# A change to a kernel

A Trainium2 kernel in Tile for eight cores. Each change is traced through the code before it is run; then its result is given, and at the end why.

## The inputs

From the reference program:

~~~python
kernel_name = 'mk_seq_postln_d2_jaxref_r8_f10104'
~~~

The reference program's inputs, by name, type and shape, before any split over the cores:

~~~text
L0_attn_hidden_states: bfloat16 [2, 1024, 256]
L0_attn_Wqkv_w: bfloat16 [4096, 256]
L0_attn_Wqkv_b: bfloat16 [4096]
L0_attn_lambda_q1: bfloat16 [128]
L0_attn_lambda_k1: bfloat16 [128]
L0_attn_lambda_q2: bfloat16 [128]
L0_attn_lambda_k2: bfloat16 [128]
L0_attn_subln_w: bfloat16 [256]
L0_attn_out_w: bfloat16 [256, 2048]
L0_attn_out_b: bfloat16 [256]
L0_ffn_W1: bfloat16 [1024, 256]
L0_ffn_W2: bfloat16 [256, 1024]
L0_ffn_W3: bfloat16 [1024, 256]
L1_attn_Wq: bfloat16 [256, 256]
L1_attn_bq: bfloat16 [256]
L1_attn_Wk: bfloat16 [256, 256]
L1_attn_bk: bfloat16 [256]
L1_attn_Wv: bfloat16 [256, 256]
L1_attn_bv: bfloat16 [256]
L1_attn_Wo: bfloat16 [256, 256]
L1_attn_bo: bfloat16 [256]
L1_ffn_w12: bfloat16 [8, 256, 256]
L1_ffn_w3: bfloat16 [8, 256, 128]
L1_ffn_router_w: bfloat16 [8, 256]
L1_ffn_expert_bias: bfloat16 [8]
L1_ffn_sw1: bfloat16 [1024, 256]
L1_ffn_sw2: bfloat16 [1024, 256]
L1_ffn_sw3: bfloat16 [256, 1024]
~~~

## The kernel

This version passes the check below. Parts that the changes do not touch are left out, as marked.

~~~python
import math
import numpy as np
import concourse.bass as bass
from concourse import mybir
from concourse.libnrt import (
    PhysicalAddress,
    get_dma_mask_from_physical,
    logical_to_physical_core_id,
)
BF = mybir.dt.bfloat16
HF = mybir.dt.float16
F32 = mybir.dt.float32
# ... lines 13 to 15 left out
POOL = mybir.EngineType.Pool
# ... lines 17 to 55 left out
def kernel(tc, ins, outs):
# ... lines 57 to 90 left out
        for ht in range(4):
# ... lines 92 to 106 left out
    with ExitStack() as es:
        wp = es.enter_context(tc.sbuf_pool(name="wp", bufs=1))
        sm = es.enter_context(tc.sbuf_pool(name="sm", bufs=3))
        wk = es.enter_context(tc.sbuf_pool(name="wk", bufs=2))
        l0_stack = ExitStack()
        l0 = l0_stack.enter_context(tc.sbuf_pool(name="l0", bufs=1))
        l0_psum = ExitStack()
        pS = es.enter_context(tc.psum_pool(name="pS", bufs=2))
        pO = l0_psum.enter_context(tc.psum_pool(name="pO", bufs=3))
        pX = l0_psum.enter_context(tc.psum_pool(name="pX", bufs=1))
        def S_tile():
            return pS.tile([128, 2, 512], F32, name="ps_s", tag="s")
# ... lines 119 to 125 stand in the diff
        wkT = l0.tile([128, 2, 256], BF, name="wkT")
        wqT = l0.tile([128, 2, 512], BF, name="wqT")
        wvT = l0.tile([128, 2, 256], BF, name="wvT")
        outwT = l0.tile([128, 4, 256], BF, name="outwT")
        w1T = wp.tile([128, 2, 1024], BF, name="w1T")
        w3T = wp.tile([128, 2, 1024], BF, name="w3T")
        w2T = l0.tile([128, 8, 256], BF, name="w2T")
        sw1T = wp.tile([128, 2, 1024], BF, name="sw1T")
        sw2T = wp.tile([128, 2, 1024], BF, name="sw2T")
        sw3T = wp.tile([128, 8, 256], BF, name="sw3T")
        w12T = wp.tile([128, 2, 2048], BF, name="w12T")
        we3T = wp.tile([128, 1, 2048], BF, name="we3T")
# ... lines 138 to 161 left out
        ident, m0, hadt = (ct[:, 128 * i : 128 * i + 128] for i in range(3))
# ... lines 163 to 172 left out
        outb = wp.tile([128, 256], BF, name="outb")
        G(out=outb[:], in_=ins["L0_attn_out_b"][:].partition_broadcast(128))
        cl = wp.tile([128, 384 + 1024 + 12], HF, name="cl")
        G(out=cl[:], in_=d_late[:, :])
        cd = wp.tile([128, 1376], HF, name="cd")
        G(cd[:], d_dyn[bass.ds(g_po * 128, 128), :])
        wqr = wp.tile([128, 2, 256], BF, name="wqr")
        wkr = wp.tile([128, 2, 256], BF, name="wkr")
        wvr = wp.tile([128, 2, 256], BF, name="wvr")
        wor = wp.tile([128, 2, 256], BF, name="wor")
        for f, t_, n in ((G, wqr, "Wq"), (G, wkr, "Wk"), (D, wvr, "Wv"), (D, wor, "Wo")):
            f(out=t_[:], in_=ins["L1_attn_" + n][:, :].rearrange("(a p) n -> p a n", p=128))
        bqk = wp.tile([128, 6], BF, name="bqk")
        for i, n in enumerate(("bq", "bk", "bv")):
            D(out=bqk[:, 2 * i : 2 * i + 2], in_=ins["L1_attn_" + n][:].rearrange("(a p) -> p a", p=128))
        bo = wp.tile([128, 256], BF, name="bo")
        D(out=bo[:], in_=ins["L1_attn_bo"][:].partition_broadcast(128))
        rwT = wp.tile([128, 2, 8], BF, name="rwT")
        for a in range(2):
# ... lines 192 to 201 stand in the diff
        nhalf = wp.tile([128, 1], F32, name="nhalf")
        nc.vector.memset(nhalf[:], -0.5)
        epst = wp.tile([128, 1], F32, name="epst")
# ... lines 205 to 207 left out
        def rsqrt_eps(var, eps, mul=1.0):
            v = sm.tile([128, 1], F32, name="rs_v")
            nc.vector.tensor_scalar(out=v[:], in0=var, scalar1=16.0 * mul, scalar2=16.0 * eps, op0=ALU.mult, op1=ALU.add)
            v4 = sm.tile([128, 1], F32, name="rs_v4")
            nc.vector.tensor_scalar(out=v4[:], in0=var, scalar1=4.0 * mul, scalar2=4.0 * eps, op0=ALU.mult, op1=ALU.add)
# ... lines 213 to 216 left out
            nc.vector.tensor_scalar(out=y[:].bitcast(I32), in0=y[:].bitcast(I32), scalar1=0x5F3759E0, scalar2=None, op0=ALU.add)
            for w in (v, v4):
                q = sm.tile([128, 1], F32, name="rs_q")
                nc.vector.scalar_tensor_tensor(out=q[:], in0=y[:], scalar=w[:], in1=y[:], op0=ALU.mult, op1=ALU.mult)
# ... lines 221 to 224 left out
        def layernorm(dst, ps, mul=1.0, on_pool=True):
            st = sm.tile([128, 6], F32, name="ln_st")
            nc.vector.bn_stats(out=st[:], in_=ps)
            mv = sm.tile([128, 2], F32, name="ln_mv")
            nc.vector.bn_aggr(out=mv[:], in_=st[:])
            eps = EPS / mul**2
            if on_pool:
                v = sm.tile([128, 1], F32, name="ln_v")
                nc.vector.tensor_scalar(out=v[:], in0=mv[:, 1:2], scalar1=eps, scalar2=None, op0=ALU.add)
                rs = sm.tile([128, 1], F32, name="ln_rs")
                nc.gpsimd.tensor_tensor(out=rs[:], in0=v[:], in1=nhalf[:], op=ALU.pow)
            else:
                rs = rsqrt_eps(mv[:, 1:2], eps)
            nc.vector.tensor_scalar(out=dst, in0=ps, scalar1=mv[:, 0:1], scalar2=rs[:], op0=ALU.subtract, op1=ALU.mult)
        def transposed(src, dst):
            tp = pool["x"].tile([128, 2, 128], HF, name="tp", tag="x")
# ... lines 241 to 260 stand in the diff
        qkvbf = wp.tile([128, 6], F32, name="qkvbf")
        nc.vector.tensor_copy(qkvbf[:], qkvb[:])
        qT = [l0.tile([128, 4, 512], BF, name=f"qT{t}") for t in range(2)]
        kT = [l0.tile([128, 2, 512], BF, name=f"kT{t}") for t in range(2)]
        va = [l0.tile([128, 4, 258], BF, name=f"va{t}") for t in range(2)]
        for t in range(2):
            nc.vector.memset(va[t][:, :, 256:258], 1.0)
        def evac(dst, src, bcol, on_act):
            if on_act:
                nc.scalar.activation(dst, src, AF.Identity, bias=qkvbf[:, bcol : bcol + 1])
            else:
                nc.vector.tensor_scalar(out=dst, in0=src, scalar1=qkvbf[:, bcol : bcol + 1], scalar2=None, op0=ALU.add)
        def proj_k(qb):
            ps = S_tile()
# ... lines 275 to 280 stand in the diff
            ps = S_tile()
            for m in range(2):
                h = 2 * hp + m
                for a in range(2):
                    nc.tensor.matmul(
                        ps[:, m, :],
                        lhsT=wqT[:, a, 128 * h : 128 * h + 128],
                        rhs=xT[qb][:, a, :].rearrange("p (i j c) -> p i c j", i=4, c=4),
# ... lines 289 to 303 stand in the diff
                    in1=vb[:].unsqueeze(1).broadcast_to([128, 2, 256]),
                    op=ALU.add,
# ... lines 306 to 313 stand in the diff
                ps = S_tile()
                for m in range(2):
                    nc.tensor.matmul(
                        ps[:, m, c0:512],
                        lhsT=kT[kt // 4][:, m, 128 * (kt % 4) : 128 * (kt % 4) + 128],
                        rhs=qT[qb][:, 2 * hp + m, c0:512],
                        start=True,
# ... lines 321 to 326 stand in the diff
                        in0=pt[:, :, c0 : c0 + 128],
                        in1=m0.unsqueeze(1).broadcast_to([128, 2, 128]),
                        op=ALU.mult,
                    )
# ... lines 331 to 338 stand in the diff
                om = O_tile()
                o.append(om)
                for kt in range(i + 1):
                    nc.tensor.matmul(
                        om[:, 0:257],
                        lhsT=pts[qb, hp, kt][:, m, col : col + 128],
                        rhs=va[kt // 4][:, kt % 4, 0:257],
                        start=kt == 0,
                        stop=kt == i,
                    )
                nc.vector.reciprocal(rlall[:, i, hp, m : m + 1], om[:, 256:257])
                if m == 1:
                    t2 = sm.tile([128, 256], F32, name="t2")
# ... lines 352 to 360 stand in the diff
            rr = sm.tile([128, 1], F32, name="rr")
            if i >= 4 and hp:
                rr = rsqrt_eps(ss[:], EPS, 1.0 / 256)
            else:
                lg = sm.tile([128, 1], F32, name="lg")
# ... lines 366 to 386 stand in the diff
        cur = bA
        steps = []
        for st, h in enumerate((1, 2, 4)):
            sv = (w2T, bA, bB)[st][:].rearrange("p (n two h) d -> p n two h d", two=2, h=h)
            dv = (bA, bB, bA)[st][:].rearrange("p (n two h) d -> p n two h d", two=2, h=h)
            for n in range(8 // (2 * h)):
                for j in range(h):
                    for o_, op in ((0, ALU.add), (1, ALU.subtract)):
                        steps.append((dv[:, n, o_, j], sv[:, n, 0, j], sv[:, n, 1, j], op))
        def butterfly(n):
            for o_, a_, b_, op in steps[:n]:
                nc.gpsimd.tensor_tensor(out=o_, in0=a_, in1=b_, op=op)
            del steps[:n]
        def fold_w2(a):
            ps = O_tile()
            nc.tensor.matmul(ps[:], lhsT=hadt, rhs=cur[:, 2 * a : 2 * a + 2, :], start=True, stop=True)
            nc.scalar.activation(w2h[:, 2 * a : 2 * a + 2, :], ps[:].rearrange("p (a b) -> p a b", a=2), AF.Copy, scale=1.0 / 64)
        def enter():
            for n_, t_ in enumerate((xT[0], xT[1], wkT, wqT, wvT, outwT, w1T, w3T, w2T, sw1T, sw2T, sw3T, w12T, we3T)):
                nc.gpsimd.tensor_copy(r1[0][0:1, 0, n_ : n_ + 1], t_[0:1, 0, 0:1])
            return es.enter_context(
                tc.collective(replica_groups=GROUPS, shared_outs=[r1[0][:], r1[1][:], G2[0][:], G2[1][:], ev[0][:], ev[1][:]], sems=6)
            )
        def group_send(make):
            for arm in tc.SwitchCoreId([POOL], n=128):
                me = arm.logical % 8
                b0 = me - me % 4
                tg = _rank_targets(arm, range(b0, b0 + 4), 4)
                for pieces in make(me % 4):
                    cc.remote_dma_fused([_transfer(pa, m, sem.sem, src(r % 4), dst) for r, pa, m in tg for sem, src, dst in [pieces]])
        def send_partial(i):
            def make(me):
                yield (
                    cc.sems[i // 4],
                    lambda r: snd[32 * r : 32 * r + 32, i, :],
                    r1[i // 4][32 * (i % 4) : 32 * (i % 4) + 32, me, :],
                )
            group_send(make)
        qkb = wp.tile([128, 2, 4], F32, name="qkb")
# ... lines 426 to 432 stand in the diff
                nc.vector.tensor_copy(qkb[:, :, par::2], ps[:].rearrange("p (n a) -> p n a", n=2))
                pw = O_tile()
                nc.tensor.matmul(pw[:], lhsT=cl[:, 128 + 128 * par : 256 + 128 * par], rhs=wor[:], start=True, stop=True)
                nc.vector.tensor_copy(wop[:, par::2, :], pw[:].rearrange("p (a n) -> p a n", a=2))
            nc.vector.tensor_scalar(out=qkb[:, 0, :], in0=qkb[:, 0, :], scalar1=0.25, scalar2=None, op0=ALU.mult)
            for ht in range(4):
                nc.gpsimd.tensor_scalar(out=qcb[:, ht, :], in0=cd[:, 256 * ht : 256 * ht + 256], scalar1=qkb[:, 0, ht : ht + 1], scalar2=None, op0=ALU.add)
            bvr = wp.tile([128, 2, 128], BF, name="bvr")
            nc.vector.tensor_copy(bvr[:], bqk[:, 4:6].unsqueeze(2).broadcast_to([128, 2, 128]))
            pb = pool["x"].tile([128, 256], F32, name="ps_bv", tag="x")
            for a in range(2):
                nc.tensor.matmul(pb[:], lhsT=bvr[:, a, :], rhs=wor[:, a, :], start=a == 0, stop=a == 1)
            nc.vector.tensor_tensor(out=bvob[:], in0=pb[:], in1=bo[:], op=ALU.add)
        wqp = wp.tile([128, 2, 16, 32], BF, name="wqp")
        wkp = wp.tile([128, 2, 16, 32], BF, name="wkp")
        xob = wp.tile([128, 2, 256], HF, name="xob")
        lself = wp.tile([128, 128], F32, name="lself")
        hmf = wp.tile([128, 12], F32, name="hmf")
        kc = cl[:, 384:1408]
        P_ = nc.gpsimd
        prep = []
        for t_, s_ in ((wqp, wqr), (wkp, wkr)):
            for a in range(2):
                prep.append((P_.memset, t_[:, a], 0.0))
                prep.append((P_.tensor_copy, t_[:, a, :, 0:16], s_[:, a, :].rearrange("p (h d) -> p h d", d=16)))
        prep.append((P_.tensor_copy, lself[:], cl[:, 0:128]))
# ... lines 459 to 464 stand in the diff
            del prep[:n]
        def lambdas():
            lp = wp.tile([128, 2], F32, name="lp")
            lv = lamt[:].rearrange("p (a b) -> p a b", b=2)
            nc.gpsimd.tensor_tensor(out=lp[:].unsqueeze(2), in0=lv[:, :, 0:1], in1=lv[:, :, 1:2], op=ALU.mult)
# ... lines 470 to 472 left out
            nc.scalar.activation(le[:], lps[:], AF.Exp)
            nc.gpsimd.tensor_scalar(out=nlam[:], in0=le[:, 0:1], scalar1=le[:, 1:2], scalar2=LAMBDA_INIT, op0=ALU.subtract, op1=ALU.add)
            subs = wp.tile([128, 2], F32, name="subs")
            nc.gpsimd.tensor_scalar(out=subs[:], in0=subw[:], scalar1=1.0 - LAMBDA_INIT, scalar2=None, op0=ALU.mult)
            for c in range(4):
                nc.gpsimd.tensor_scalar(out=owT[:, c, :], in0=outwT[:, c, :], scalar1=subs[:, c % 2 : c % 2 + 1], scalar2=None, op0=ALU.mult)
        last = {}
        x2b = [None, None]
        x2T = [None, None]
        def ffn_round(h_out, gw, uw, xin, cw=None):
            ps = S_tile()
            for n, w in ((0, gw), (1, uw)):
                for j in range(4):
                    for a in range(2):
# ... lines 487 to 526 stand in the diff
            def make(me):
# ... lines 528 to 651 stand in the diff
        def l1_q(t):
            ps = pool["x"].tile([128, 512], F32, name="ps_q", tag="x")
            for ht in range(4):
                for a in range(2):
# ... lines 656 to 661 stand in the diff
            )
            for hr in range(4):
                nc.vector.tensor_scalar(out=q2m[t][:, hr], in0=q2[:], scalar1=hmf[:, hr : hr + 1], scalar2=None, op0=ALU.mult)
        def l1_kv(t):
            G3 = l1.tile([128, 2, 512], HF, name="G3", bufs=2)
            for a in range(2):
                (nc.vector.tensor_copy if a else nc.gpsimd.tensor_copy)(
# ... lines 669 to 687 stand in the diff
                    nc.scalar.copy(dst, src)
        starts = (0, 128, 224, 288)
        mk1 = cd[:, 1024:1344]
        onT = [[l1.tile([128, 2, 128], HF, name=f"onT{t}{g}") for g in range(2)] for t in range(2)]
        rcall = [l1.tile([128, 4, 128], F32, name=f"rcall{t}") for t in range(2)]
        def masked(dst, n):
            m = mk1 if n == 1 else mk1.unsqueeze(1).broadcast_to([128, n, 320])
            nc.vector.tensor_tensor(out=dst, in0=dst, in1=m, op=ALU.mult)
        def l1_score(ps, t, kh, h, base):
            ht, hr = divmod(h, 4)
            for kk in range(4):
                lo = 32 * kk if kh == t else 0
                c0 = base + (starts[kk] if kh == t else 128 * kk)
                nc.tensor.matmul(
                    ps[:, c0 : c0 + 128 - lo], lhsT=k1[kh][:, ht, 128 * kk : 128 * kk + 128], rhs=q2m[t][:, hr, ht, lo:128], start=True, stop=kh != t or h >= STEEP
                )
                if kh == t and h < STEEP:
                    nc.tensor.matmul(ps[:, c0 : c0 + 32], lhsT=ident, rhs=cd[:, 1344:1376], start=False, stop=True)
        def l1_pv(ot, t, kh, h, pt, base, first, last):
            hr = h % 4
            for kk in range(4):
                lo = 32 * kk if kh == t else 0
                c0 = base + (starts[kk] if kh == t else 128 * kk)
                nc.tensor.matmul(
                    ot[:, lo:128],
                    lhsT=v_of(kh, kk, h),
                    rhs=pt[:, c0 : c0 + 128 - lo],
                    start=False,
                    stop=last and hr == 3 and kk == 3,
                    skip_group_check=True,
                )
# ... lines 719 to 754 stand in the diff
        def l1_out(t):
            ps = pool["x"].tile([128, 256], F32, name="ps_r", tag="x")
            nc.tensor.matmul(ps[:], lhsT=ident, rhs=x2b[t][:], start=True, stop=False)
# ... lines 758 to 769 stand in the diff
            se = sm.tile([128, 8], F32, name="se")
            nc.vector.tensor_tensor(out=se[:], in0=sc[:], in1=eb[:], op=ALU.add)
# ... lines 772 to 777 left out
            nc.vector.scalar_tensor_tensor(out=k0[:], in0=hmf[:, 4:12], scalar=mf[:, 0:1], in1=sc[:], op0=ALU.is_equal, op1=ALU.mult)
            k1_ = sm.tile([128, 8], F32, name="k1_")
            nc.vector.scalar_tensor_tensor(out=k1_[:], in0=hmf[:, 4:12], scalar=mf[:, 1:2], in1=sc[:], op0=ALU.is_equal, op1=ALU.mult)
            nc.vector.tensor_tensor(out=k0[:], in0=k0[:], in1=k1_[:], op=ALU.add)
            su = sm.tile([128, 1], F32, name="su")
            nc.vector.reduce_sum(su[:], k0[:], axis=AX.X)
# ... lines 784 to 792 stand in the diff
                x3T[t],
# ... lines 794 to 808 stand in the diff
                x3T[t],
                cws[:],
            )
        def ffn1_down(t):
            py = O_tile()
            nc.tensor.matmul(py[:, 0:256], lhsT=ident2[:], rhs=x3[t][:], start=True, stop=False)
            for j in range(16):
                rhs = sw3T[:, j, :] if j < 8 else we3T[:, 0, 256 * (j - 8) : 256 * (j - 8) + 256]
                nc.tensor.matmul(py[:, 0:256], lhsT=h1[t][:, j, :], rhs=rhs, start=False, stop=j == 15)
            fin = wp.tile([128, 256], BF, name=f"fin{t}")
            layernorm(fin[:], py[:, 0:256], mul=0.5)
            inc = cc.remote_dma_broadcast_einops(ev[t][:], fin[:], remote_sem=cc.sems[4 + t], repeat="R p d -> S p R d")
            cc.wait_inc(cc.sems[4 + t], inc, acquire=[ev[t][:]])
            for b in range(2):
# ... lines 823 to 857 stand in the diff
~~~

## The check

Each version is built for the chip and then run in the instruction-level simulator with its race detector on. The run must end, and the outputs must be finite and agree with the reference within bounds. A version can fail by a data race, a semaphore race, a deadlock, NaN or inf, wrong values, a read of memory that it has not written, or a refusal by the build. The simulator fills memory that was never written with NaN and refuses most reads of bytes that still belong to an earlier tile. Tile gives a tile its slot at its first write; tiles of one tag take their slots in the order in which the code first writes them, while other ready work may be reordered; a deadlock over slots is found when the kernel is built.

## Change 1, to the kernel above

~~~diff
--- before.py
+++ after.py
@@ -119,7 +119,9 @@
         pool = {}
         def O_tile():
             return pool["o"].tile([128, 512], F32, name="ps_o", tag="o")
-        pool["o"], pool["x"] = pO, pX
+        def R_tile():
+            return pool["r"].tile([128, 512], F32, name="ps_o", tag="o" if pool["r"] is pO else "x")
+        pool["o"], pool["x"], pool["r"] = pO, pX, pO
         T = nc.sync.dma_start_transpose
         wq = ins["L0_attn_Wqkv_w"]
         xT = [l0.tile([128, 2, 512], BF, name=f"xT{t}") for t in range(2)]
@@ -192,10 +194,18 @@
             D(out=rwT[:, a, :], in_=ins["L1_ffn_router_w"][:, 128 * a : 128 * a + 128].rearrange("e p -> p e"))
         eb = wp.tile([128, 8], BF, name="eb")
         D(out=eb[:], in_=ins["L1_ffn_expert_bias"][:].partition_broadcast(128))
+        vbase = (0, 672, 768, 128)
+        v1p = [wp.tile([128, 4, 1408], HF, name=f"v1p{t}") for t in range(2)]
+        def v_of(t, kk, h):
+            g, r = divmod(h, 4)
+            w0 = 160 * g + vbase[r] - 32 * r
+            return v1p[t][:, kk, w0 : w0 + 128]
         onesf = wp.tile([128, 128], F32, name="onesf")
         nc.vector.memset(onesf[:], 1.0)
         warm = wp.tile([128, 512], BF, name="warm")
         nc.vector.memset(warm[:], 0.0)
+        for kk in range(4):
+            nc.vector.memset(v1p[0][:, kk], 0.0)
         wps = S_tile()
         for _ in range(9):
             nc.tensor.matmul(wps[:, 0, :], lhsT=warm[:, 0:128], rhs=warm[:], start=True, stop=True)
@@ -241,20 +251,6 @@
             for e in range(2):
                 nc.tensor.transpose(tp[:, e, :], src[:, 128 * e : 128 * e + 128], ident)
             nc.scalar.copy(dst, tp[:])
-        vbase = (0, 672, 768, 128)
-        v1p = [wp.tile([128, 4, 1408], HF, name=f"v1p{t}") for t in range(2)]
-        def v_of(t, kk, h):
-            g, r = divmod(h, 4)
-            w0 = 160 * g + vbase[r] - 32 * r
-            return v1p[t][:, kk, w0 : w0 + 128]
-        for t in range(2):
-            for kk in range(4):
-                (nc.gpsimd if t else nc.vector).memset(v1p[t][:, kk], 0.0)
-            for b0 in vbase:
-                ones = v1p[t][:, :, b0 : b0 + 640].rearrange("p k (g w) -> p k g w", w=160)[:, :, :, 16:17]
-                (nc.gpsimd if t else nc.vector).memset(ones, 1.0)
-        ident2 = wp.tile([128, 128], HF, name="ident2")
-        nc.vector.tensor_scalar(out=ident2[:], in0=ident, scalar1=2.0, scalar2=None, op0=ALU.mult)
         r1 = [wp.tile([128, 4, 256], HF, name=f"r1{t}") for t in range(2)]
         G2 = [wp.tile([128, 4, 2, 128], HF, name=f"G2{t}") for t in range(2)]
         ev = [wp.tile([128, 8, 256], BF, name=f"ev{t}") for t in range(2)]
@@ -275,6 +271,7 @@
             for m in range(2):
                 for a in range(2):
                     nc.tensor.matmul(ps[:, m, :], lhsT=wkT[:, a, 128 * m : 128 * m + 128], rhs=xT[qb][:, a, :], start=a == 0, stop=a == 1)
+            yield
             for m in range(2):
                 evac(kT[qb][:, m, :], ps[:, m, :], 4 + m, False)
         def proj_q(qb, hp):
@@ -289,15 +286,17 @@
                         start=a == 0,
                         stop=a == 1,
                     )
+            yield
             for m in range(2):
                 evac(qT[qb][:, 2 * hp + m, :], ps[:, m, :], 2 * hp + m, m == 0)
-        def proj_v(qb, ihs):
-            for ih in ihs:
+        def proj_v(qb, ih):
+            if True:
                 ps = S_tile()
                 for m in range(2):
                     i = 2 * ih + m
                     for a in range(2):
                         nc.tensor.matmul(ps[:, m, 0:256], lhsT=xT[qb][:, a, 128 * i : 128 * i + 128], rhs=wvT[:, a, :], start=a == 0, stop=a == 1)
+                yield
                 nc.vector.tensor_tensor(
                     out=va[qb][:, 2 * ih : 2 * ih + 2, 0:256],
                     in0=ps[:, :, 0:256],
@@ -306,8 +305,8 @@
                 )
         scale = 128**-0.5
         pts = {}
-        def score(qb, hp, kts):
-            for kt in kts:
+        def score(qb, hp, kt):
+            if True:
                 c0 = max(0, 128 * kt - 512 * qb)
                 pt = l0.tile([128, 2, 512], BF, name="pt", bufs=14)
                 pts[qb, hp, kt] = pt
@@ -321,6 +320,7 @@
                         stop=True,
                     )
                 nc.scalar.activation(pt[:, :, c0:512], ps[:, :, c0:512], AF.Exp, scale=scale)
+                yield
                 if 128 * kt >= 512 * qb:
                     nc.vector.tensor_tensor(
                         out=pt[:, :, c0 : c0 + 128],
@@ -331,8 +331,7 @@
         nlam = wp.tile([128, 1], F32, name="nlam")
         rlall = wp.tile([128, 8, 2, 2], F32, name="rlall")
         oTs = {}
-        ods, obs = {}, {}
-        def pvA(i, hp):
+        def pv(i, hp):
             qb, col = i // 4, 128 * (i % 4)
             o = []
             for m in (1, 0):
@@ -352,9 +351,7 @@
                     nc.vector.tensor_scalar(out=t2[:], in0=om[:, 0:256], scalar1=rlall[:, i, hp, 1:2], scalar2=nlam[:], op0=ALU.mult, op1=ALU.mult)
             od = sm.tile([128, 256], F32, name="od")
             nc.vector.scalar_tensor_tensor(out=od[:], in0=o[1][:, 0:256], scalar=rlall[:, i, hp, 0:1], in1=t2[:], op0=ALU.mult, op1=ALU.subtract)
-            ods[i, hp] = od
-        def pvB(i, hp):
-            od = ods.pop((i, hp))
+            yield
             sq = sm.tile([128, 256], BF, name="sq")
             ss = sm.tile([128, 1], F32, name="ss")
             nc.scalar.activation(sq[:], od[:], AF.Square, accum_out=ss[:])
@@ -366,21 +363,23 @@
                 nc.scalar.activation(lg[:], ss[:], AF.Ln, scale=1.0 / 256, bias=epst[:])
                 nc.scalar.activation(rr[:], lg[:], AF.Exp, scale=-0.5)
             ob = sm.tile([128, 256], HF, name="ob")
+            yield
             nc.vector.tensor_scalar(out=ob[:], in0=od[:], scalar1=rr[:], scalar2=None, op0=ALU.mult)
-            obs[i, hp] = ob
-        def pvC(i, hp):
-            ob = obs.pop((i, hp))
+            yield
             if (i, 0) not in oTs:
                 oTs[i, 0] = l0.tile([128, 4, 128], HF, name="oTs", bufs=5)
             transposed(ob, oTs[i, 0][:, 2 * hp : 2 * hp + 2, :])
+            if hp:
+                yield
+                op = pool["x"].tile([128, 256], F32, name="op", tag="x")
+                for e in range(4):
+                    nc.tensor.matmul(op[:], lhsT=oTs[i, 0][:, e, :], rhs=owT[:, e, :], start=e == 0, stop=e == 3)
+                nc.vector.tensor_copy(snd[:, i, :], op[:])
+                if i >= 4:
+                    send_partial(i)
         snd = l0.tile([128, 8, 256], HF, name="snd")
         owT = l0.tile([128, 4, 256], HF, name="owT")
-        def outproj(i):
-            op = pool["x"].tile([128, 256], F32, name="op", tag="x")
-            for e in range(4):
-                nc.tensor.matmul(op[:], lhsT=oTs[i, 0][:, e, :], rhs=owT[:, e, :], start=e == 0, stop=e == 3)
-            nc.vector.tensor_copy(snd[:, i, :], op[:])
-        es.enter_context(tc.manual_schedule(engines={POOL, mybir.EngineType.PE, mybir.EngineType.Activation}))
+        es.enter_context(tc.manual_schedule(engines={POOL, mybir.EngineType.PE, mybir.EngineType.Activation, mybir.EngineType.DVE}))
         bA = l0.tile([128, 8, 256], HF, name="bA")
         bB = l0.tile([128, 8, 256], HF, name="bB")
         w2h = wp.tile([128, 8, 256], HF, name="w2h")
@@ -426,7 +425,9 @@
         qcb = wp.tile([128, 4, 256], F32, name="qcb")
         wop = wp.tile([128, 4, 256], HF, name="wop")
         bvob = wp.tile([128, 256], F32, name="bvob")
+        ident2 = wp.tile([128, 128], HF, name="ident2")
         def l1_constants():
+            nc.vector.tensor_scalar(out=ident2[:], in0=ident, scalar1=2.0, scalar2=None, op0=ALU.mult)
             for par in range(2):
                 ps = pool["x"].tile([128, 4], F32, name="ps_b", tag="x")
                 nc.tensor.matmul(ps[:], lhsT=cl[:, 128 + 128 * par : 256 + 128 * par], rhs=bqk[:, 0:4], start=True, stop=True)
@@ -459,6 +460,12 @@
         prep.append((P_.tensor_copy, hmf[:], cl[:, 1408:1420]))
         for t in range(2):
             prep.append((lambda o_, a_, b_: P_.tensor_tensor(out=o_, in0=a_, in1=b_, op=ALU.add), xob[:, t, :], xown[:, t, :], outb[:]))
+        for kk in range(4):
+            prep.append((P_.memset, v1p[1][:, kk], 0.0))
+        for t in range(2):
+            for b0 in vbase:
+                ones = v1p[t][:, :, b0 : b0 + 640].rearrange("p k (g w) -> p k g w", w=160)[:, :, :, 16:17]
+                prep.append((P_.memset, ones, 1.0))
         def l1_prep(n):
             for f, *args in prep[:n]:
                 f(*args)
@@ -487,40 +494,54 @@
                         nc.tensor.matmul(ps[:, n, 128 * j : 128 * j + 128], lhsT=w(j, a), rhs=xin[:, a, :], start=a == 0, stop=a == 1)
             th = wk.tile([128, 512], F32, name="th")
             nc.scalar.activation(th[:], ps[:, 0, :], AF.Tanh, scale=0.5)
+            yield
             sg = wk.tile([128, 512], HF, name="sg")
             nc.vector.scalar_tensor_tensor(out=sg[:], in0=th[:], scalar=1.0, in1=ps[:, 0, :], op0=ALU.add, op1=ALU.mult)
             if cw is not None:
                 nc.vector.tensor_tensor(out=sg[:], in0=sg[:], in1=cw, op=ALU.mult)
             nc.vector.tensor_tensor(out=h_out.rearrange("p j t -> p (j t)"), in0=ps[:, 1, :], in1=sg[:], op=ALU.mult)
         x1, x1T, hT, x2 = {}, {}, {}, {}
-        def ffn0_norm(t):
-            ps = pool["x"].tile([128, 256], F32, name="ps_r", tag="x")
-            nc.tensor.matmul(ps[:], lhsT=ident, rhs=xob[:, t, :], start=True, stop=False)
+        def ffn0(t):
+            ps = R_tile()[:, 0:256]
+            nc.tensor.matmul(ps, lhsT=ident, rhs=xob[:, t, :], start=True, stop=False)
             for s in range(4):
-                nc.tensor.matmul(ps[:], lhsT=ident, rhs=r1[t][:, s, :], start=False, stop=s == 3)
+                nc.tensor.matmul(ps, lhsT=ident, rhs=r1[t][:, s, :], start=False, stop=s == 3)
             x1[t] = wk.tile([128, 256], HF, name="x1")
-            layernorm(x1[t][:], ps[:], on_pool=t == 1)
-        def ffn0_turn(t):
+            layernorm(x1[t][:], ps, on_pool=False)
+            yield
+            yield
             x1T[t] = wk.tile([128, 2, 128], HF, name="x1T")
             transposed(x1[t], x1T[t][:])
             hT[t] = wk.tile([128, 8, 128], HF, name="hT")
-        def ffn0_round(t, k):
-            ffn_round(
-                hT[t][:, 4 * k : 4 * k + 4, :],
-                lambda j, a: w1T[:, a, 512 * k + 128 * j : 512 * k + 128 * j + 128],
-                lambda j, a: w3T[:, a, 512 * k + 128 * j : 512 * k + 128 * j + 128],
-                x1T[t],
-            )
-        def ffn0_down(t):
-            ps = pool["x"].tile([128, 256], F32, name="ps_r", tag="x")
-            nc.tensor.matmul(ps[:], lhsT=ident, rhs=x1[t][:], start=True, stop=False)
+            yield
+            rounds = [
+                ffn_round(
+                    hT[t][:, 4 * k : 4 * k + 4, :],
+                    lambda j, a, k=k: w1T[:, a, 512 * k + 128 * j : 512 * k + 128 * j + 128],
+                    lambda j, a, k=k: w3T[:, a, 512 * k + 128 * j : 512 * k + 128 * j + 128],
+                    x1T[t],
+                )
+                for k in range(2)
+            ]
+            next(rounds[0])
+            yield
+            next(rounds[1])
+            next(rounds[0], None)
+            yield
+            next(rounds[1], None)
+            yield
+            ps = R_tile()[:, 0:256]
+            nc.tensor.matmul(ps, lhsT=ident, rhs=x1[t][:], start=True, stop=False)
             for j in range(8):
-                nc.tensor.matmul(ps[:], lhsT=hT[t][:, j, :], rhs=w2h[:, j, :], start=False, stop=j == 7)
+                nc.tensor.matmul(ps, lhsT=hT[t][:, j, :], rhs=w2h[:, j, :], start=False, stop=j == 7)
             x2[t] = wk.tile([128, 256], HF, name="x2")
-            layernorm(x2[t][:], ps[:], on_pool=t == 1)
-        def ffn0_x2T(t):
+            layernorm(x2[t][:], ps, on_pool=False)
+            yield
+            yield
             x2T[t] = wp.tile([128, 2, 128], HF, name=f"x2T{t}")
             transposed(x2[t], x2T[t][:])
+            yield
+            share(t)
         def share(t):
             x2b[t] = wp.tile([128, 256], HF, name=f"x2b{t}")
             nc.gpsimd.tensor_tensor(out=x2b[t][:], in0=x2[t][:], in1=bvob[:], op=ALU.add)
@@ -528,124 +549,75 @@
                 yield (cc.sems[2 + t], lambda r: x2T[t][:], G2[t][:, me, :, :])
             group_send(make)
             cc.wait_inc(cc.sems[2 + t], 16, acquire=[G2[t][:]], expected_ns=3500)
-        proj_k(0)
-        proj_q(0, 0)
-        score(0, 0, [0])
-        proj_q(0, 1)
-        score(0, 0, [1])
-        proj_v(0, [0])
-        score(0, 0, [2])
-        proj_v(0, [1])
-        score(0, 0, [3])
-        score(0, 1, [0])
+        active = []
+        def tick(*new):
+            for g in [*active, *new]:
+                if next(g, g) is g:
+                    if g in active:
+                        active.remove(g)
+                elif g not in active:
+                    active.append(g)
+        def call(f, *args):
+            f(*args)
+            yield
+        def send_first():
+            for i in range(4):
+                send_partial(i)
+            cc.wait_inc(cc.sems[0], 64, acquire=[r1[0][:]])
+            butterfly(24)
+        tick(proj_k(0))
+        tick(proj_q(0, 0))
+        tick()
+        tick(score(0, 0, 0))
+        tick(proj_q(0, 1))
+        tick(score(0, 0, 1))
+        tick(proj_v(0, 0))
+        tick(score(0, 0, 2))
+        tick(proj_v(0, 1))
         lambdas()
-        pvA(0, 0)
-        score(0, 1, [1])
-        pvA(1, 0)
-        score(0, 1, [2])
-        pvB(0, 0)
-        pvA(2, 0)
-        score(0, 1, [3])
-        pvC(0, 0)
-        pvB(1, 0)
-        pvA(3, 0)
-        proj_k(1)
-        pvC(1, 0)
-        pvB(2, 0)
-        pvA(0, 1)
-        proj_q(1, 0)
-        pvC(2, 0)
-        pvB(3, 0)
-        pvA(1, 1)
-        score(1, 0, [0])
-        pvC(3, 0)
-        pvB(0, 1)
-        proj_v(1, [0])
-        pvA(2, 1)
-        score(1, 0, [1])
-        pvC(0, 1)
-        pvB(1, 1)
-        proj_v(1, [1])
-        pvA(3, 1)
-        score(1, 0, [2])
-        outproj(0)
-        pvC(1, 1)
-        pvB(2, 1)
-        score(1, 0, [3])
-        outproj(1)
-        pvC(2, 1)
-        pvB(3, 1)
-        score(1, 0, [4])
-        proj_q(1, 1)
-        outproj(2)
-        pvC(3, 1)
-        pvA(4, 0)
-        score(1, 0, [5])
-        outproj(3)
-        l1_prep(12)
+        l1_prep(99)
+        tick(score(0, 0, 3))
+        tick(score(0, 1, 0), pv(0, 0))
+        tick(score(0, 1, 1), pv(1, 0))
+        tick(score(0, 1, 2), pv(2, 0))
+        tick(score(0, 1, 3), pv(3, 0))
+        tick(proj_k(1), pv(0, 1))
+        tick(proj_q(1, 0), pv(1, 1))
+        tick(score(1, 0, 0), proj_v(1, 0))
+        tick(pv(2, 1), score(1, 0, 1))
+        tick(proj_v(1, 1), pv(3, 1))
+        tick(score(1, 0, 2), proj_q(1, 1))
+        tick(score(1, 0, 3))
+        tick(score(1, 0, 4))
+        tick(pv(4, 0), score(1, 0, 5))
         cc = enter()
-        for i in range(4):
-            send_partial(i)
-        cc.wait_inc(cc.sems[0], 64, acquire=[r1[0][:]])
-        butterfly(24)
-        score(1, 0, [6])
-        pvB(4, 0)
-        pvA(5, 0)
-        score(1, 0, [7])
-        score(1, 1, [0])
-        pvC(4, 0)
-        pvB(5, 0)
-        pvA(6, 0)
-        score(1, 1, [1])
-        score(1, 1, [2])
-        pvC(5, 0)
-        pvB(6, 0)
-        pvA(7, 0)
-        score(1, 1, [3])
-        score(1, 1, [4])
-        pvC(6, 0)
-        pvB(7, 0)
-        pvA(4, 1)
-        score(1, 1, [5])
-        pvC(7, 0)
-        pvA(5, 1)
-        score(1, 1, [6])
-        pvB(4, 1)
-        ffn0_norm(0)
-        score(1, 1, [7])
-        pvC(4, 1)
-        pvB(5, 1)
-        pvA(6, 1)
-        fold_w2(0)
-        fold_w2(1)
-        outproj(4)
-        send_partial(4)
-        pvC(5, 1)
-        pvB(6, 1)
-        ffn0_turn(0)
-        pvA(7, 1)
-        fold_w2(2)
-        fold_w2(3)
-        outproj(5)
-        send_partial(5)
-        pvC(6, 1)
-        pvB(7, 1)
-        ffn0_round(0, 0)
-        outproj(6)
-        send_partial(6)
-        pvC(7, 1)
-        ffn0_round(0, 1)
-        outproj(7)
-        send_partial(7)
+        send_first()
+        tick(pv(5, 0), score(1, 0, 6))
+        tick(score(1, 0, 7))
+        tick(pv(6, 0), score(1, 1, 0))
+        tick(score(1, 1, 1))
+        tick(pv(7, 0), score(1, 1, 2))
+        tick(score(1, 1, 3))
+        tick(score(1, 1, 4))
+        tick(pv(4, 1), score(1, 1, 5))
+        tick(score(1, 1, 6))
+        tick(pv(5, 1), score(1, 1, 7))
+        tick(ffn0(0))
+        tick(call(fold_w2, 0), call(fold_w2, 1))
+        tick(pv(6, 1))
+        tick(call(fold_w2, 2), call(fold_w2, 3))
+        tick(pv(7, 1))
+        tick(call(l1_constants))
+        for _ in range(4):
+            tick()
         cc.wait_inc(cc.sems[1], 64, acquire=[r1[1][:]])
-        ffn0_down(0)
-        l1_constants()
-        ffn0_x2T(0)
-        share(0)
+        while active:
+            tick()
         l0_psum.close()
         l0_stack.close()
         pool["o"] = es.enter_context(tc.psum_pool(name="pO2", bufs=2, reuse_waits="tile"))
         pool["x"] = es.enter_context(tc.psum_pool(name="pX2", bufs=2, reuse_waits="tile"))
+        pool["r"] = pool["x"]
         l1 = es.enter_context(tc.sbuf_pool(name="l1", bufs=1, reuse_waits="tile"))
         q2m = [l1.tile([128, 4, 4, 128], HF, name=f"q2m{t}") for t in range(2)]
         k1 = [l1.tile([128, 4, 512], HF, name=f"k1{t}") for t in range(2)]
@@ -656,6 +628,7 @@
                     nc.tensor.matmul(
                         ps[:, 128 * ht : 128 * ht + 128], lhsT=wqp[:, a, 4 * ht : 4 * ht + 4, :], rhs=x2T[t][:, a, :], start=a == 0, stop=a == 1
                     )
+            yield
             q2 = l1.tile([128, 4, 128], HF, name="q2", bufs=2)
             nc.vector.scalar_tensor_tensor(
                 out=q2[:], in0=ps[:].rearrange("p (h j) -> p h j", h=4), scalar=0.25, in1=qcb[:, :, 128 * t : 128 * t + 128], op0=ALU.mult, op1=ALU.add
@@ -669,19 +642,26 @@
                     G3[:, a, :].rearrange("p (k r j) -> p r k j", r=4, j=32),
                     G2[t][:, :, a, :].rearrange("p r (k j) -> p r k j", j=32),
                 )
-            for ht in range(4):
-                ps = S_tile()[:, 0, :]
-                for a in range(2):
-                    nc.tensor.matmul(ps[:, :], lhsT=wkp[:, a, 4 * ht : 4 * ht + 4, :], rhs=G3[:, a, :], start=a == 0, stop=a == 1)
-                nc.vector.scalar_tensor_tensor(
-                    out=k1[t][:, ht, :], in0=ps[:, :], scalar=qkb[:, 1, ht : ht + 1], in1=kc[:, 512 * t : 512 * t + 512], op0=ALU.add, op1=ALU.add
-                )
+            yield
+            for hh in range(2):
+                ps = S_tile()
+                for n in range(2):
+                    ht = 2 * hh + n
+                    for a in range(2):
+                        nc.tensor.matmul(ps[:, n, :], lhsT=wkp[:, a, 4 * ht : 4 * ht + 4, :], rhs=G3[:, a, :], start=a == 0, stop=a == 1)
+                yield
+                for n in range(2):
+                    ht = 2 * hh + n
+                    nc.vector.scalar_tensor_tensor(
+                        out=k1[t][:, ht, :], in0=ps[:, n, :], scalar=qkb[:, 1, ht : ht + 1], in1=kc[:, 512 * t : 512 * t + 512], op0=ALU.add, op1=ALU.add
+                    )
             for kp in range(2):
                 ps = S_tile()
                 for j in range(2):
                     kt = 2 * kp + j
                     for a in range(2):
                         nc.tensor.matmul(ps[:, j, 0:256], lhsT=G3[:, a, 128 * kt : 128 * kt + 128], rhs=wvr[:, a, :], start=a == 0, stop=a == 1)
+                yield
                 for r in range(4):
                     src = ps[:, :, 0:256].rearrange("p j (g r d) -> p j g r d", r=4, d=16)[:, :, :, r, :]
                     dst = v1p[t][:, 2 * kp : 2 * kp + 2, vbase[r] : vbase[r] + 640].rearrange("p j (g w) -> p j g w", w=160)[:, :, :, 0:16]
@@ -719,36 +699,32 @@
         def l1_norm(ot, t, g):
             osb = l1.tile([128, 256], F32, name="osb", bufs=2)
             nc.scalar.copy(osb[:], ot[:, 0:256])
+            yield
             pl = pool["x"].tile([128, 256], F32, name="ps_l", tag="x")
             nc.tensor.matmul(pl[:], lhsT=lself[:], rhs=osb[:], start=True, stop=True)
+            yield
             rc = rcall[t][:, 2 * g : 2 * g + 2, :].rearrange("p h j -> p (h j)")
             nc.vector.reciprocal(rc, pl[:])
             nc.vector.tensor_tensor(out=onT[t][g][:].rearrange("p h j -> p (h j)"), in0=osb[:], in1=rc, op=ALU.mult)
-        def attend(t, kh, ots, first, last, pairs=range(8)):
+        def attend(t, kh, ots, first, last, hh):
             w = 320 if kh == t else 512
-            def weigh(hh, pt):
-                g, ht = hh // 4, hh // 2
-                for n in range(2):
-                    l1_pv(ots[g][:, 128 * (ht % 2) : 128 * (ht % 2) + 128], t, kh, 2 * hh + n, pt[:, n, :], 0, first, last)
-                if last and hh % 4 == 3:
-                    l1_norm(ots[g], t, g)
-            prev = None
-            for hh in pairs:
-                g, ht = hh // 4, hh // 2
-                if first and hh % 4 == 0:
-                    ots.append(O_tile())
-                    nc.tensor.matmul(ots[g][:, 0:256], lhsT=warm[:, 0:128], rhs=warm[:, 0:256], start=True, stop=False, skip_group_check=True)
-                ps = S_tile()
-                for n in range(2):
-                    l1_score(ps[:, n, :], t, kh, 2 * hh + n, 0)
-                pt = l1.tile([128, 2, 512], BF, name="p1", bufs=4)
-                nc.scalar.activation(pt[:, :, 0:w], ps[:, :, 0:w], AF.Exp)
-                if kh == t:
-                    masked(pt[:, :, 0:320], 2)
-                if prev:
-                    weigh(*prev)
-                prev = (hh, pt)
-            weigh(*prev)
+            g, ht = hh // 4, hh // 2
+            if first and hh % 4 == 0:
+                ots.append(O_tile())
+                nc.tensor.matmul(ots[g][:, 0:256], lhsT=warm[:, 0:128], rhs=warm[:, 0:256], start=True, stop=False, skip_group_check=True)
+            ps = S_tile()
+            for n in range(2):
+                l1_score(ps[:, n, :], t, kh, 2 * hh + n, 0)
+            pt = l1.tile([128, 2, 512], BF, name="p1", bufs=4)
+            nc.scalar.activation(pt[:, :, 0:w], ps[:, :, 0:w], AF.Exp)
+            yield
+            if kh == t:
+                masked(pt[:, :, 0:320], 2)
+            yield
+            for n in range(2):
+                l1_pv(ots[g][:, 128 * (ht % 2) : 128 * (ht % 2) + 128], t, kh, 2 * hh + n, pt[:, n, :], 0, first, last)
+            if last and hh % 4 == 3:
+                yield from l1_norm(ots[g], t, g)
         x3 = [l1.tile([128, 256], HF, name=f"x3{t}") for t in range(2)]
         x3T = [l1.tile([128, 2, 128], HF, name=f"x3T{t}") for t in range(2)]
         cb = [l1.tile([128, 8], HF, name=f"cb{t}") for t in range(2)]
@@ -758,12 +734,14 @@
             for ht in range(4):
                 nc.tensor.matmul(ps[:], lhsT=onT[t][ht // 2][:, ht % 2, :], rhs=wop[:, ht, :], start=False, stop=ht == 3)
             layernorm(x3[t][:], ps[:])
-        def l1_turn(t):
+            yield
+            yield
             transposed(x3[t], x3T[t][:])
-        def router(t):
+            yield
             pl = pool["x"].tile([128, 8], F32, name="ps_rt", tag="x")
             for a in range(2):
                 nc.tensor.matmul(pl[:], lhsT=x3T[t][:, a, :], rhs=rwT[:, a, :], start=a == 0, stop=a == 1)
+            yield
             sc = sm.tile([128, 8], F32, name="sc")
             nc.scalar.activation(sc[:], pl[:], AF.Tanh, scale=0.5)
             nc.vector.tensor_scalar(out=sc[:], in0=sc[:], scalar1=0.5, scalar2=0.5, op0=ALU.mult, op1=ALU.add)
@@ -784,9 +762,11 @@
             nc.vector.tensor_scalar(out=su[:], in0=su[:], scalar1=1e-9, scalar2=None, op0=ALU.add)
             nc.vector.reciprocal(su[:], su[:])
             nc.vector.tensor_scalar(out=cb[t][:], in0=k0[:], scalar1=su[:], scalar2=None, op0=ALU.mult)
+            cbb[t] = l1.tile([128, 8, 128], HF, name="cbb", bufs=2)
+            nc.gpsimd.tensor_copy(cbb[t][:], cb[t][:].unsqueeze(2).broadcast_to([128, 8, 128]))
         h1 = [l1.tile([128, 16, 128], HF, name=f"h1{t}") for t in range(2)]
         def ffn1_shared(t, k):
-            ffn_round(
+            yield from ffn_round(
                 h1[t][:, 4 * k : 4 * k + 4, :],
                 lambda j, a: sw1T[:, a, 512 * k + 128 * j : 512 * k + 128 * j + 128],
                 lambda j, a: sw2T[:, a, 512 * k + 128 * j : 512 * k + 128 * j + 128],
@@ -794,15 +774,12 @@
             )
         cbb = {}
         def ffn1_routed(t, k):
-            if k == 0:
-                cbb[t] = l1.tile([128, 8, 128], HF, name="cbb", bufs=2)
-                nc.gpsimd.tensor_copy(cbb[t][:], cb[t][:].unsqueeze(2).broadcast_to([128, 8, 128]))
             cps = O_tile()
             for j in range(4):
                 nc.tensor.matmul(cps[:, 128 * j : 128 * j + 128], lhsT=cbb[t][:, 4 * k + j, :], rhs=ident, start=True, stop=True)
             cws = l1.tile([128, 512], HF, name="cws", bufs=2)
             nc.scalar.copy(cws[:], cps[:])
-            ffn_round(
+            yield from ffn_round(
                 h1[t][:, 8 + 4 * k : 12 + 4 * k, :],
                 lambda j, a: w12T[:, a, 1024 * k + 256 * j : 1024 * k + 256 * j + 128],
                 lambda j, a: w12T[:, a, 1024 * k + 256 * j + 128 : 1024 * k + 256 * j + 256],
@@ -823,35 +800,43 @@
                 ovw = out[b, 512 * t : 512 * t + 512, :].rearrange("(j c) d -> j (c d)", c=4)
                 nc.sync.dma_start(out=ovw, in_=ev[t][:, 4 * b : 4 * b + 4, :].rearrange("j c d -> j (c d)"))
         ot0, ot1 = [], []
-        ffn0_norm(1)
-        l1_q(0)
-        ffn0_turn(1)
-        l1_kv(0)
-        ffn0_round(1, 0)
-        ffn0_round(1, 1)
-        attend(0, 0, ot0, True, True, range(0, 4))
-        ffn0_down(1)
-        attend(0, 0, ot0, True, True, range(4, 8))
-        ffn0_x2T(1)
-        share(1)
-        l1_q(1)
-        attend(1, 0, ot1, True, False, range(0, 4))
-        l1_out(0)
-        attend(1, 0, ot1, True, False, range(4, 8))
-        l1_turn(0)
-        l1_kv(1)
-        router(0)
-        attend(1, 1, ot1, False, True)
-        ffn1_shared(0, 0)
-        l1_out(1)
-        ffn1_shared(0, 1)
-        ffn1_routed(0, 0)
-        l1_turn(1)
-        router(1)
-        ffn1_routed(0, 1)
-        ffn1_shared(1, 0)
-        ffn1_down(0)
-        ffn1_shared(1, 1)
-        ffn1_routed(1, 0)
-        ffn1_routed(1, 1)
-        ffn1_down(1)
+        tick(l1_q(0))
+        tick(l1_kv(0))
+        for _ in range(4):
+            tick()
+        tick(ffn0(1))
+        for hh in range(8):
+            tick(attend(0, 0, ot0, True, True, hh))
+        while active:
+            tick()
+        tick(l1_q(1), l1_out(0))
+        tick()
+        for hh in range(8):
+            tick(attend(1, 0, ot1, True, False, hh))
+        tick(l1_kv(1))
+        while active:
+            tick()
+        for hh in range(8):
+            tick(attend(1, 1, ot1, False, True, hh))
+        tick(ffn1_shared(0, 0))
+        tick()
+        tick(ffn1_shared(0, 1))
+        tick()
+        tick(l1_out(1))
+        tick(ffn1_routed(0, 0))
+        tick()
+        tick(ffn1_routed(0, 1))
+        tick()
+        tick()
+        tick(call(ffn1_down, 0))
+        tick(ffn1_shared(1, 0))
+        tick(ffn1_shared(1, 1))
+        while active:
+            tick()
+        tick(ffn1_routed(1, 0))
+        tick(ffn1_routed(1, 1))
+        while active:
+            tick()
+        tick(call(ffn1_down, 1))
+        while active:
+            tick()
~~~

### Trace

1. The hunks in order.
- `R_tile` draws a one-bank tile from `pool["r"]`, first pO tag "o", later pX2 tag "x".
- `v1p`, `vbase` and `v_of` move up. The zeros of `v1p[0]` go to DVE; the zeros of `v1p[1]` and all ones go into `prep` on Pool.
- `ident2` moves into `l1_constants`.
- proj, score, pv, `ffn_round`, `ffn0`, `l1_q`, `l1_kv`, `attend`, `l1_norm` and `l1_out` become generators.
- DVE joins `manual_schedule`.
- `ffn0` layernorms use `on_pool=False`, and `share` moves to the end of `ffn0`.
- `cbb` is made in `l1_out`, and `l1_kv` uses both halves of an S tile.
- `tick` drives everything.

2. Does `tick` run each generator correctly? `next(g, g) is g` is true only on exhaustion. The loop walks a fresh list, so `active.remove(g)` skips nothing. New generators are appended after one step. Existing work therefore advances before new work.

3. S slots (2), first trips. `tick(proj_k(0))` takes S1. The next tick evacuates it, then `proj_q(0,0)` takes S2. An empty tick evacuates `qT`, and `score(0,0,0)` takes S3 with `kT` and `qT` already written. `proj_q(0,1)`, S4, is evacuated before `score(0,0,1)` takes S5. `proj_v(0,0)` is evacuated one tick later. No more than two S tiles are open.

4. Producers before pv. `pv(0,0)` runs after the mask of score(0,0,0), the `va` evacuation and `lambdas()`. `pv(3,0)` runs in the tick after `score(0,0,3)` is masked. `pv(4,0)` reads `pts[1,0,0..4]`; its tick first advances score 104 through its mask. `pv(5,0)` comes after 105's mask, and `pv(7,0)` after 107's. `pv(4,1)` follows 114's mask, which the same tick emits first. `pv(7,1)` follows 117's mask, two ticks or more earlier.

5. `pt`, bufs=14. Eight tiles for qb=0 plus 100..105 make 14. The fifteenth, 106, takes the place of 000, whose readers pv(0..3,0) are long emitted. 116 needs 100 freed; its last reader, `pv(7,0)`, stands in the tick of 112. 117 needs 101, and the same reader frees it.

6. `sm` (3) under in-order DVE: can DVE wait for a slot freed by its own later instruction? `od` is written in tick T and last read in T+2, before any new pv's `od`, because old work goes first. Two are held when a third is written. `ob` is written at T+2 and read at T+3. The `rsqrt_eps` result of pv(5,1) is held across one `ffn0` layernorm; two live results fit three slots. Lines 221 to 224 are left out, so whether more tiles are made there is not visible; the visible line updates `y` in place.

7. O (3) and x (1) in layer 0. Each `om` has its DVE readers emitted within the same pv step; folds and R tiles are read within their own step. In pX, `tp` is copied by ACT and `op` by DVE directly after writing. No x tile stays open across a yield there. `oTs`, bufs=5: tile 5 reuses tile 0, whose `op` matmul came many ticks before.

8. `ffn0(0)`. Its first step reads `r1[0]`, after `send_first` waited for 64 on `sems[0]`. fold 0 and 1 follow one tick later, fold 2 and 3 two ticks after that. `rounds[0]` takes one S, `rounds[1]` the other, with no score between. The down projection reads `w2h` in the first empty tick, after all four folds. `butterfly(24)` covers 3 stages of 8 operations.

9. The four empty ticks: down plus send 6; pv(7,1) transpose; `x2T` plus send 7; `share(0)`. `bvob` is written by `l1_constants` before them. Could the `sems[2]` wait before the `sems[1]` wait close a cycle over cores? Every core issues sends 4..7 before its share, and its share sends before it waits. No core's send depends on a later wait, so both counts are reached. Each wait keeps its own semaphore and total.

10. Moved initialisation. `l1_prep(99)` drains all 24 entries: 12 old ones, 4 zero blocks, 8 ones blocks. `v1p[0]` is zeroed on DVE earlier, then gets ones on Pool; Tile orders the two writes. `l1_kv` writes data columns later. `ident2` is written before `ffn1_down`. memset on SBUF is legal for Pool.

11. Layer 1. `l1_q(0)` finishes, then `l1_kv(0)` runs G3, S for hh=0, evacuate and S for hh=1, evacuate and S for kp=0, then kp=1. Its last copies come in the tick of `ffn0(1)`, before the first attend. Each `ps[:, n, :]` is one 512-fp32 bank, as the Trainium skill's PSUM page demands for a matmul output.

12. Suspicion: `ffn0(1)` beside attend. At hh=2 `rounds[0]` takes S(k) and attend 2 takes S(k+1). At hh=3 `next(rounds[1])` wants S(k+2), and `next(rounds[0], None)` with the DVE readers of S(k) is emitted after it. Is that a cycle? S(k+1) is read only by attend 2's Exp, already emitted, so a slot comes free without `rounds[0]`. Even on strict rotation the DVE readers of S(k) need only S(k) and `th` from an earlier tanh; DVE's previous work is masks of earlier attends. PE would wait for DVE, while DVE waits for nothing of `rounds[1]`. No cycle results. `th` has two slots for the two rounds.

13. x (2) in layer 1. At hh=6 attend 3's `pl` opens; at hh=7 `tp` for `x2T` takes the other slot before `reciprocal` frees `pl`. `l1_q(1)` and `l1_out(0)` hold one each, and both are read or evacuated before `tp`. `p1` has 4 slots with three live.

14. O (2) in layer 1. `ot0` g=0 is copied at hh=5, g=1 opens at hh=4. Both are drained by `while active` before `ot1`. `ot1` holds both slots until attend(1,1) norms copy out. The first `cps` comes after a7's copy. Each accumulating bank is cleared by its own `start=True` matmul on `warm`, and nothing else shares that bank.

15. End. `cbb[0]` is written at hh=2 of attend(1,0), before `ffn1_routed(0,0)`; `cbb[1]` before `ffn1_routed(1,0)`. `ffn1_down(0)` comes after routed(0,1) finished in an empty tick. `x3T[1]` is written before `ffn1_shared(1,0)`. The h1 quarters of t=1 are all emitted before `ffn1_down(1)`. Pool's `pow` in layernorm has operands in SBUF.

16. Weighing. No read precedes its writer and no in-order queue meets a slot cycle in the printed lines. The riskiest place is the S slot for `rounds[1]` at hh=3; it is closed by `nc.scalar.activation(pt[:, :, 0:w], ps[:, :, 0:w], AF.Exp)` of attend 2. Should this be wrong, a build-time deadlock is the likely form. A pass is forecast.

Verdict before the run: it passes the check (chance of passing: 80 in 100).

### Result

The version passed the check.

## Why change 1 passed

A near version deadlocked:

~~~text
concourse.bass_interp.DeadlockException: Deadlock detected!
Tile op_1510 (needed by I-1511, InstMatmult from kernel.py::374) is waiting for a slot of tag 'x' of pool 'pX' (bufs=1); all of that tag's slots are held by ps_r_1504.
If the tiles on a line above must be live at the same time, raise bufs= for their tag or give some of them another tag.
Core 0, ins I-1512, InstMatmult from kernel.py::374 deadlocked waiting for instruction I-1511, InstMatmult from kernel.py::374 to start in instruction I-1512
Core 0, ins I-1513, InstMatmult from kernel.py::374 deadlocked waiting for instruction I-1512, InstMatmult from kernel.py::374 to start in instruction I-1513
[cut]
~~~

From that version to this one (the hunks that bear on the fault; 6 others are left out):

~~~diff
--- before.py
+++ after.py
@@ -120,5 +120,7 @@
         def O_tile():
             return pool["o"].tile([128, 512], F32, name="ps_o", tag="o")
-        pool["o"], pool["x"] = pO, pX
+        def R_tile():
+            return pool["r"].tile([128, 512], F32, name="ps_o", tag="o" if pool["r"] is pO else "x")
+        pool["o"], pool["x"], pool["r"] = pO, pX, pO
         T = nc.sync.dma_start_transpose
         wq = ins["L0_attn_Wqkv_w"]
@@ -501,11 +503,10 @@
         x1, x1T, hT, x2 = {}, {}, {}, {}
         def ffn0(t):
-            ps = pool["x"].tile([128, 256], F32, name="ps_r", tag="x")
-            nc.tensor.matmul(ps[:], lhsT=ident, rhs=xob[:, t, :], start=True, stop=False)
+            ps = R_tile()[:, 0:256]
+            nc.tensor.matmul(ps, lhsT=ident, rhs=xob[:, t, :], start=True, stop=False)
             for s in range(4):
-                nc.tensor.matmul(ps[:], lhsT=ident, rhs=r1[t][:, s, :], start=False, stop=s == 3)
-            yield
+                nc.tensor.matmul(ps, lhsT=ident, rhs=r1[t][:, s, :], start=False, stop=s == 3)
             x1[t] = wk.tile([128, 256], HF, name="x1")
-            layernorm(x1[t][:], ps[:], on_pool=False)
+            layernorm(x1[t][:], ps, on_pool=False)
             yield
             yield
~~~

The tight place is `pX`, whose tag "x" has one slot, now that `tick` interleaves generators and DVE keeps the written order.

In the near version `ffn0` took `ps_r` from tag "x" and yielded before `layernorm`. The next tick advances older work first. `pv(4, 1)`, started three ticks before `ffn0(0)`, there reaches its fifth step: the `op` matmuls, then `nc.vector.tensor_copy(snd[:, i, :], op[:])`.

So `op` needs the slot of `ps_r`. That slot is freed by the layernorm, which stands behind the `snd` copy on DVE, and the copy waits for `op`. The message names exactly `op_1510` waiting and `ps_r_1504` holding. The five numbers between 1504 and 1511's tile 1510 fit the five matmuls of `ffn0`'s first product, so the likely partner is `pv(4, 1)`.

The passing version has `layernorm(x1[t][:], ps, on_pool=False)` directly after the matmuls, with no yield, so the readers precede the `snd` copy on DVE. `R_tile` also draws the tile from `pO`, tag "o", away from `op`. Which of the two edits alone suffices: not run. The rule comes from the code's order and the message: an in-order engine must not wait, even by way of another engine, for a slot that its own later instruction frees.

On a chip. No chip run of this version is shown, and a pass in the simulator leaves that open.

The trace in hindsight. Step 7 decided it: "folds and R tiles are read within their own step" and "No x tile stays open across a yield there" exclude the near version's cycle. Step 16 nevertheless ranked the S slot for `rounds[1]` as riskiest; the run points to tag "x".

Step 4, "pv(3,0) runs in the tick after score(0,0,3) is masked": the mask falls in the tick of `pv(0, 0)`, so three ticks earlier.

Step 6, "Two are held when a third is written": in issue order the oldest `od` is read first, leaving one unread.

Step 13, "three live": in issue order the oldest `p1` is consumed first, so two, counting the new one.

Steps 8 and 9 speak as if `cc.wait_inc` waited in place: by default it only declares a count and holds no engine, and the later reads of the buffers in `acquire=` wait for it. Their conclusions stand.

Step 6's left-out lines 221 to 224 and step 12's rotation doubt made no deadlock, as the clean build shows.

To carry over. When a kernel is turned into interleaved generators under a manual order that includes DVE, check each tile of a one-slot PSUM tag held across a yield: list what the other generators issue in the next tick and whether its consumer stands ahead of the freeing read on the same engine.
